# A change to a kernel

A Trainium2 kernel in raw Bass. Each change is traced through the code before it is run; then its result is given, and at the end why.

## The inputs

The reference program's inputs, by name, type and shape:

~~~text
x: float32 [128, 128, 256]
ctx_1024: float32 [128, 128, 256]
L0_attn_W_qkv: float32 [256, 768]
L0_attn_b_qkv: float32 [768]
L0_attn_W_proj: float32 [256, 256]
L0_attn_b_proj: float32 [256]
L0_xattn_Wi_w: float32 [8, 768]
L0_xattn_Wi_b: float32 [8]
L0_xattn_Wf_w: float32 [8, 768]
L0_xattn_Wf_b: float32 [8]
L0_xattn_gn_w: float32 [256]
L0_xattn_gn_b: float32 [256]
L0_ffn_W1: float32 [1024, 256]
L0_ffn_b1: float32 [1024]
L0_ffn_W2: float32 [256, 1024]
L0_ffn_b2: float32 [256]
L0_ffn_scale: float32 []
~~~

## The kernel

This version passes the check below. Parts that the changes do not touch are left out, as marked.

~~~python
from contextlib import ExitStack
import math
import numpy as np
import concourse.bass as bass
from concourse import mybir
F32 = mybir.dt.float32
BF16 = mybir.dt.bfloat16
F32R = mybir.dt.float32r
ACT = mybir.ActivationFunctionType
ALU = mybir.AluOpType
AX_X = mybir.AxisListType.X
P = 128
D = 256
S = 128
G = 4
# ... lines 16 to 21 stand in the diff
R = 4
CB = 4
U = D // CB
EPS = 1e-5
SCALE = (D // 16) ** -0.5
TAU = math.sqrt(HD)
# ... lines 28 to 34 left out
class Stage:
# ... lines 36 to 38 left out
    def on(self, it):
        return not isinstance(it, int) or self.first <= it <= self.last
class Counter:
    def __init__(self, handle, stage, per, base):
        self.h, self.stage, self.per, self.base = handle, stage, per, base
    def at(self, it, k):
        if isinstance(it, int) and it < self.stage.first:
            return self.base
        if isinstance(it, int) and it > self.stage.last:
            return self.base + self.stage.steps * self.per
        return it * self.per + (self.base + k - self.stage.first * self.per)
class Chain:
    def __init__(self, handle, per):
        self.h, self.per, self.total = handle, per, 0
    def start(self, it):
        self.it, self.k = it, 0
# ... lines 55 to 71 left out
def build(nc, x, ctx_in, W_qkv, b_qkv, W_proj, b_proj, Wi_w, Wi_b, Wf_w, Wf_b, gn_w, gn_b,
# ... lines 73 to 78 left out
    CROSS = Stage(1, NG)
    FFN = Stage(2, NG + 1)
    ctx = ExitStack()
    with ctx:
        def sb(name, shape, dt=F32):
            return ctx.enter_context(nc.sbuf_tensor(name, shape, dt))
# ... lines 85 to 87 left out
        def per_step(name, stage, per):
            c = Counter(sem(name), stage, per, 0 if stage is COMING else 1)
            if stage is not COMING:
                opened.append(c)
            return c
        def run(engine, step, chain=None):
# ... lines 94 to 112 left out
        WgT = sb("WgT", [P, 4, 32])
# ... lines 114 to 118 left out
        sel_g = sb("sel_g", [P, G, CB * R])
        bias_row = sb("bias_row", [P, 1])
        pick = sb("pick", [96, 32], BF16)
        ident_h = sb("ident_h", [P, P], BF16)
        later = sb("later", [P, P], BF16)
# ... lines 124 to 143 left out
        PT = sb("PT", [P, N])
        pxT = sb("pxT", [P, KD, N])
# ... lines 146 to 152 stand in the diff
        xg = sb("xg", [P, G, D])
        gate = sb("gate", [P, P])
# ... lines 155 to 161 left out
        parts = sb("parts", [99, 2, P], BF16)
        moving = sb("moving", [99, G * HEADS, P], BF16)
# ... lines 164 to 170 stand in the diff
        v32 = sb("v32", [P, G * HEADS])
        cden = sb("cden", [P, G * HEADS])
        harg = sb("harg", [P, G * HEADS])
        hrs0 = sb("hrs0", [P, G * HEADS])
        htmp = sb("htmp", [P, G * HEADS])
        hrs = sb("hrs", [P, G * HEADS])
# ... lines 177 to 182 left out
        Z = sb("Z", [P, KD, G, 32])
        tok = sb("tok", [P, S])
        Zo = sb("Zo", [P, KD, 32])
        E = sb("E", [P, 2, P])
        T = sb("T", [P, N])
        Ev = sb("Ev", [P, D])
# ... lines 189 to 199 left out
        def bank(name):
            return ctx.enter_context(nc.psum_tensor(name, [P, 512], F32))
        TAB = [bank("TA"), bank("TB")]
        UAB = [bank("UA"), bank("UB")]
        DD = bank("DD")
        QQ = bank("QQ")
        PV = bank("PV")
        GT = bank("GT")
        UP = UAB + [PV, TAB[1]]
        QKB = [TAB[0], QQ, GT, DD]
        DB = [DD, QQ]
# ... lines 211 to 213 left out
        w1n = [raw[:, 1024 * i:1024 * i + 1024].rearrange("p (q d) -> p q d", q=4) for i in range(2)]
        w2n = [raw[:, 2048 + 1024 * i:3072 + 1024 * i] for i in range(2)]
# ... lines 216 to 223 stand in the diff
        bp_b = sc[:, 0:D]
        RAWB = UAB + [PV, GT, DD, QQ] + UAB
# ... lines 226 to 239 left out
        blocks_loaded = per_step("blocks_loaded", SELF, HEADS * 16)
        e_loaded = per_step("e_loaded", CROSS, 16)
# ... lines 242 to 247 stand in the diff
        qT_mm = per_step("qT_mm", COMING, 2)
        gate_mm = per_step("gate_mm", CROSS, 1)
# ... lines 250 to 254 left out
        PT_mm = per_step("PT_mm", SELF, 1)
# ... lines 256 to 262 stand in the diff
        down_mm = per_step("down_mm", FFN, G)
# ... lines 264 to 272 left out
        QKs_ok = per_step("QKs_ok", CROSS, 8)
        h_ok = per_step("h_ok", FFN, KH)
        lnsig_ok = per_step("lnsig_ok", CROSS, 1)
        probs_ok = per_step("probs_ok", SELF, 1)
# ... lines 277 to 283 stand in the diff
        gT_ok = per_step("gT_ok", FFN, 1)
# ... lines 285 to 297 left out
        parts_ok = per_step("parts_ok", CROSS, 1)
# ... lines 299 to 305 stand in the diff
        x3_ok = per_step("x3_ok", CROSS, 1)
        ot_ok = per_step("ot_ok", FFN, G)
        xb_ok = per_step("xb_ok", SELF, 1)
        vc_ok = per_step("vc_ok", CROSS, 1)
# ... lines 310 to 317 left out
        row = lambda a: a.rearrange("(o n) -> o n", o=1).broadcast_to([P, a.shape[0]])
        def w1_turned(i):
            return RAWB[i][:, :].rearrange("p (r u c) -> p r u c", r=2, c=CB)
        def w1_parts(i):
            half = slice((i % 2) * 512, (i % 2) * 512 + 512)
            return [w[:, i // 2, half].rearrange("p (r c u) -> p r u c", r=2, c=CB) for w in (W1h, W1l)]
        block = ctx.enter_context(nc.Block())
        @block.sync
        def _(sp):
            def load(dst, src, signal=s_load):
                sp.dma_start(dst, src, allow_slow_non_contiguous=True).then_inc(signal, 16)
            sp.dma_start(xin[:, :, :], x_g[0]).then_inc(x_loaded.h, 16)
            load(wn, W_qkv.rearrange("(k p) e -> p k e", p=P), s_load_a)
            load(wp, W_proj.rearrange("(k p) o -> p k o", p=P), s_load_a)
# ... lines 332 to 338 left out
            for c in range(CB):
                load(b1c[64 * (c % 2):64 * (c % 2) + 64, c // 2:KH:2],
                     b1.rearrange("(r u c) -> u r c", r=R, c=CB)[:, :, c])
# ... lines 342 to 344 left out
            sp.wait_ge(s_zero, 1)
# ... lines 346 to 348 left out
            load(Ev[BIAS_ROW:BIAS_ROW + 1, :], b2.rearrange("(o n) -> o n", o=1), s_gbias)
            def e_rows(it):
                sp.wait_ge(up_mm.h, up_mm.at(it, KH))
                sp.wait_ge(xn_ok[2].h, xn_ok[2].at(it, 1))
                sp.dma_start(E[0::8, :, :], xn3[1:2 * R:2, :, :].rearrange("r b (j c) -> r b j c", j=2))\
                  .then_inc(e_loaded.h, 16)
            def t_rows(it):
                sp.wait_ge(t_ok.h, t_ok.at(it, 1))
                sp.wait_ge(up_mm.h, up_mm.at(it, 0))
                for b in range(G):
                    sp.dma_start(T[8 * b::32, b * S:(b + 1) * S], tok[32 * b:32 * b + R, :])\
                      .then_inc(t_loaded.h, 16)
            def ev_rows(it):
                sp.wait_ge(adapt_mm.h, adapt_mm.at(it, 0))
                for r in range(R):
                    for b in range(G):
                        sp.dma_start(Ev[8 * b + r::32, r * U:(r + 1) * U],
                                     xn3[9 + 2 * r:10 + 2 * r, b, :].rearrange("o (c u) -> o c u", c=CB))\
                          .then_inc(ev_loaded.h, 16)
            def step(it):
                if FFN.on(it):
                    t_rows(it)
# ... lines 371 to 376 stand in the diff
                if CROSS.on(it):
                    sp.wait_ge(parts_ok.h, parts_ok.at(it, 1))
                    for i in range(3):
                        sp.dma_start(moving[96 + i:97 + i, :, :], parts[32 * i:32 * i + 32, 1, :])\
                          .then_inc(moving_loaded.h, 16)
                if FFN.on(it):
                    ev_rows(it)
                if SELF.on(it):
                    sp.wait_ge(y_ok.h, y_ok.at(it, 1))
                    for h in range(HEADS):
                        sp.dma_start(ctx_blocks[32 * (h % 4):32 * (h % 4) + 32, h // 4, :, :],
                                     c_blocks[it][:, :, 32 * h:32 * h + 32]).then_inc(blocks_loaded.h, 16)
                if CROSS.on(it):
                    e_rows(it)
                if FFN.on(it):
                    sp.wait_ge(ot_ok.h, ot_ok.at(it, G))
                    sp.dma_start(o_g[it - 2], ot[:, :, :]).then_inc(stored.h, 16)
            run(sp, step)
            sp.wait_ge(x_loaded.h, x_loaded.at(LAST, 0))
            sp.wait_ge(e_loaded.h, e_loaded.at(LAST, 0))
            sp.wait_ge(ctx_loaded.h, ctx_loaded.at(LAST, 0))
            sp.wait_ge(stored.h, stored.at(LAST + 1, 0))
        @block.gpsimd
        def _(pool):
# ... lines 401 to 404 left out
            pool.memset(ident_h[:, :], 0.0)
            pool.memset(later[:, :], 0.0)
# ... lines 407 to 419 left out
            pool.affine_select(out=ident_h[:, :], in_=ident_h[:, :], compare_op=ALU.not_equal, fill=1.0,
                               base=0, pattern=[[-1, P]], channel_multiplier=1)
            pool.affine_select(out=later[:, :], in_=later[:, :], compare_op=ALU.is_ge, fill=-1e30,
                               base=0, pattern=[[1, P]], channel_multiplier=-1)
            v = centre[:, P:P + 4]
            pool.affine_select(out=v, in_=v, compare_op=ALU.not_equal, fill=1.0, base=1 - HD,
                               pattern=[[-HD, 4]], channel_multiplier=1)
            pool.memset(vc[:, :, HD - 1::HD], 1.0)
# ... lines 428 to 433 left out
                               base=-BIAS_ROW, pattern=[[-1, 1]], channel_multiplier=1)
            v = sel_g[:, :, :].rearrange("p b (c r) -> p b c r", c=CB)
            pool.affine_select(out=v, in_=v, compare_op=ALU.not_equal, fill=1.0, base=0,
                               pattern=[[-8, G], [-32, CB], [-1, R]], channel_multiplier=1)
            for t in (WgT, Z, Zo, E, T, Ev, em):
                pool.memset(t[tuple([slice(None)] * len(t.shape))], 0.0)
            pool.memset(gbias[:, :], 0.0).then_inc(s_zero, 1)
            pool.wait_ge(s_set_v, V_BIAS)
            def step(it):
                if CROSS.on(it):
# ... lines 444 to 447 left out
                    pool.tensor_tensor(xg[:, :, :], x2[:, :, :], gnb_b[:, :].unsqueeze(1).broadcast_to([P, G, D]),
                                       ALU.add).then_inc(xg_ok.h, 1)
                if SELF.on(it):
# ... lines 451 to 453 left out
                    pool.tensor_tensor(x2[:, :, :], xin[:, :, :], cvp[:, :].unsqueeze(1).broadcast_to([P, G, D]),
                                       ALU.add).then_inc(xb_ok.h, 1)
                if CROSS.on(it):
                    pool.wait_ge(ctx_loaded.h, ctx_loaded.at(it, 0))
                    pool.wait_ge(pv_mm.h, pv_mm.at(it, 0))
                    heads = ctxn[:, :, :].rearrange("p b (h d) -> p (b h) d", h=HEADS)
                    pool.tensor_tensor(vc[:, :, :].rearrange("p b (h d) -> p (b h) d", h=HEADS)[:, :, 0:HD - 1],
                                       heads[:, :, 0:HD - 1],
                                       heads[:, :, HD - 1:HD].broadcast_to([P, G * HEADS, HD - 1]),
                                       ALU.subtract).then_inc(vc_ok.h, 1)
                    for b in range(G):
                        pool.wait_ge(HT_ok.h, HT_ok.at(it, b + 1))
                        pool.tensor_tensor(Ng[:, b, :].rearrange("p (k n) -> p k n", k=2), HT[:, b % 2, :, 0:P],
                                           gnw_b[:, :].rearrange("p (k n) -> p k n", k=2), ALU.mult)\
# ... lines 468 to 470 left out
        def _(act):
            a = a_chain
            def ln_root(i, it):
                act.wait_ge(ve_ok[i].h, ve_ok[i].at(it, 1))
                a.link(act, act.activation(lv[i][:, :], ve[i][:, :], ACT.Ln))
                act.activation(rs0[i][:, :], lv[i][:, :], ACT.Exp, scale=-0.5).then_inc(rs0_ok[i].h, 1)
# ... lines 477 to 480 left out
            act.activation(rs0[0][:, :], lv[0][:, :], ACT.Exp, scale=-0.5).then_inc(rs0_ok[0].h, 1)
            def evac(it, mm, ok, banks, dst, free):
                for c in range(KD):
# ... lines 484 to 487 left out
                    act.activation(dst[:, c, :], banks[c][:, :], ACT.Copy).then_inc(ok.h, 1)
            def evac_xn1T(it):
                evac(it, xn1T_mm, xn1T_ok, TAB, xn1T, [score_mm])
            def evac_xn2T(it):
                for c in range(KD):
# ... lines 493 to 496 left out
                    act.activation(xn2T[:, c, :], DB[1 - c][:, :], ACT.Copy).then_inc(xn2T_ok.h, 1)
# ... lines 498 to 504 stand in the diff
            evac_qT(-1, 0)
            evac_qT(-1, 1)
            def step(it):
                a.start(it)
                if FFN.on(it):
                    for c in range(KD):
# ... lines 511 to 513 left out
                        act.activation(xn3T[:, c, :], (QQ, DD)[c][:, :], ACT.Copy).then_inc(xn3T_ok.h, 1)
                    for c in range(KD):
                        act.activation(xn3h[:, c, :], (QQ, DD)[c][:, :], ACT.Copy).then_inc(xn3h_ok.h, 1)
                if CROSS.on(it):
                    evac_xn2T(it)
                if FFN.on(it):
                    act.wait_ge(x3_ok.h, x3_ok.at(it, 0))
                    act.wait_ge(stored.h, stored.at(it, 0))
                    act.activation(ot[:, :, :], x3[:, :, :], ACT.Copy).then_inc(xf_ok.h, 1)
                if CROSS.on(it):
                    act.wait_ge(gate_ok.h, gate_ok.at(it, 1))
                    a.link(act, act.activation(gabs[:, :], gate[:, :], ACT.Abs))
                    a.link(act, act.activation(lsig[:, :], gabs[:, :], ACT.Exp, scale=-1.0))
                    act.activation(gabs[:, :], lsig[:, :], ACT.Ln, bias=1.0).then_inc(lnsig_ok.h, 1)
                if SELF.on(it):
                    act.wait_ge(score_mm.h, score_mm.at(it, 1))
                    act.wait_ge(rowterm_ok.h, rowterm_ok.at(it, 1))
                    for b in range(G):
                        ins = act.activation(sc[:, b * S:(b + 1) * S], TAB[0][:, b * S:(b + 1) * S], ACT.Identity,
                                             bias=rowterm[:, b:b + 1], scale=SCALE)
                    ins.then_inc(sc_ok.h, 1)
                if isinstance(it, int) and it == 0:
                    for i in range(4):
                        act.wait_ge(raw_mm, i + 1)
                        hi, _ = w1_parts(i)
                        act.activation(hi, w1_turned(i), ACT.Copy).then_inc(raw_hi, 1)
                if FFN.on(it):
                    act.preload_act_table(ACT.Gelu)
                def keep_qk(t):
                    act.wait_ge(qk_mm.h, qk_mm.at(it, t + 1))
# ... lines 544 to 551 stand in the diff
                        keep_qk(0)
                        keep_qk(1)
                    if FFN.on(it):
                        act.wait_ge(up_mm.h, up_mm.at(it, i + 1))
                        act.activation(hs_all[:, hc, :], UP[i % 4][:, :], ACT.Gelu, bias=b1c[:, hc:hc + 1])\
# ... lines 557 to 566 stand in the diff
                    act.wait_ge(ht_mm.h, ht_mm.at(it, max(b - 1, 0)))
                    act.activation(HS[:, b % 2, :], PB[b % 2][:, 0:D], ACT.Copy).then_inc(HS_ok.h, 1)
                def ht(b):
# ... lines 570 to 573 left out
                    act.activation(HT[:, b % 2, :, :].rearrange("p k n -> p (k n)"), PB[b % 2][:, 0:2 * (P + 4)], ACT.Copy).then_inc(HT_ok.h, 1)
# ... lines 575 to 577 left out
                def exps():
                    act.wait_ge(y_ok.h, y_ok.at(it, 1))
                    for b in range(G):
                        ins = act.activation(y[:, b * S:(b + 1) * S], y[:, b * S:(b + 1) * S], ACT.Exp,
                                             bias=nmx[:, b:b + 1], accum_out=psums[:, b:b + 1])
                    ins.then_inc(probs_ok.h, 1)
                def px_copy(m):
                    act.wait_ge(px_mm.h, px_mm.at(it, m + 1))
                    act.activation(pxT[:, m, :], TAB[m][:, :], ACT.Copy).then_inc(px_ok.h, 1)
                def PT_copy():
                    act.wait_ge(PT_mm.h, PT_mm.at(it, 1))
                    act.activation(PT[:, :], TAB[1][:, :], ACT.Copy).then_inc(PT_ok.h, 1)
                cross, own, coming = CROSS.on(it), SELF.on(it), COMING.on(it)
                if cross:
# ... lines 592 to 614 stand in the diff
                    ht(1)
                if own:
                    px_copy(1)
                if isinstance(it, int) and it == 0:
                    for i in range(4):
                        act.wait_ge(raw_mm, 5 + i)
                        act.activation(W2f[:, 2 * i:2 * i + 2, :],
# ... lines 622 to 630 stand in the diff
                    act.wait_ge(harg_ok.h, harg_ok.at(it, 1))
                    a.link(act, act.activation(htmp[:, :], harg[:, :], ACT.Ln))
                    act.activation(hrs0[:, :], htmp[:, :], ACT.Exp, scale=-0.5).then_inc(hrs0_ok.h, 1)
# ... lines 634 to 646 left out
        def _(dve):
            v = v_chain
            setup = [0]
            def done(ins):
                setup[0] += 1
                ins.then_inc(s_set_v, 1)
                dve.wait_ge(s_set_v, setup[0])
# ... lines 654 to 658 left out
            def ln_moments(i, link):
# ... lines 660 to 663 left out
                dve.tensor_scalar(mean[i][:, :], mean[i][:, :], 0.5, None, ALU.mult)
                dve.tensor_scalar(ve[i][:, :], ve[i][:, :], 1.0 / D, EPS, ALU.mult, ALU.add)
                link(dve.scalar_tensor_tensor(half_gap[i][:, :], half_gap[i][:, :], 0.25, half_gap[i][:, :],
                                              ALU.mult, ALU.mult))
# ... lines 668 to 673 left out
            def ln_apply(i, X, Xn):
                for b in range(G):
# ... lines 676 to 679 left out
                    ins = dve.tensor_scalar(dst, src, mean[i][:, b:b + 1], rs[i][:, b:b + 1], ALU.subtract, ALU.mult)
                ins.then_inc(xn_ok[i].h, 1)
            dve.wait_ge(x_loaded.h, 16)
            ln_stats(0, xin, done)
            dve.wait_ge(rs0_ok[0].h, 1)
            ln_scale(0, done)
            ln_apply(0, xin, xn1)
            dve.wait_ge(s_load_a, 16 * LOADS_A)
            done(dve.tensor_copy(bB, bcol[:, 2:6].rearrange("p (w k) -> p w k", w=2).unsqueeze(3)
                                 .broadcast_to([P, 2, KD, P])))
            done(dve.tensor_tensor(wgn[0:16, 0:D], wg3[:, D:2 * D], wg3[:, 2 * D:3 * D], ALU.add))
            n = 0
            for w in range(3):
                n += 1
                dve.wait_ge(s_set_pe, n)
                done(dve.tensor_copy(wT[:, w, :, :].rearrange("p k d -> p (k d)"), TAB[w % 2][:, :]))
            for k in range(KD):
                n += 1
                dve.wait_ge(s_set_pe, n)
                done(dve.tensor_copy(A_w[:, k, :], UAB[k][:, 0:D]))
            for k in range(KD):
                n += 1
                dve.wait_ge(s_set_pe, n)
                done(dve.tensor_copy(Wvp[:, k, :], UAB[k][:, 0:D]))
            n += 1
            dve.wait_ge(s_set_pe, n)
            done(dve.tensor_scalar(wrow[:, :], DD[:, 0:D], SCALE, None, ALU.mult))
            done(dve.tensor_tensor(cvp[:, :], DD[:, D:2 * D], bp_b, ALU.add))
            done(dve.tensor_copy(cq[:, :], QQ[:, 0:KD]))
            done(dve.tensor_scalar(c0[:, :], QQ[:, KD:KD + 1], SCALE, None, ALU.mult))
# ... lines 710 to 713 left out
            done(dve.tensor_reduce(own_g[:, :], sel_g[:, :, :], AX_X, ALU.add))
            done(dve.tensor_scalar(own_g[:, :], own_g[:, :], sc_b[:, 0:1], bias_row[:, 0:1], ALU.mult, ALU.add))
            dve.wait_ge(s_gbias, 16 * (2 * G + 1))
            done(dve.tensor_copy(WgT[:, :, 0:16], PV[:, 0:64].rearrange("p (k n) -> p k n", k=4)))
# ... lines 718 to 723 stand in the diff
            done(dve.tensor_scalar(last_dim[:, :], last_dim[:, :], -1.0, 1.0, ALU.mult, ALU.add))
            done(dve.tensor_tensor(centre[:, 0:P], centre[:, 0:P], ident[:, :], ALU.add))
            done(dve.tensor_scalar(centre[:, 0:P], centre[:, 0:P], last_dim[:, 0:1], None, ALU.mult))
            done(dve.tensor_copy(moving[0:96, :, :], pick[:, :].unsqueeze(2).broadcast_to([96, G * HEADS, P])))
            def row_terms(it, link):
                for b in range(G):
                    product = (sc, band_a)[b // 2][:, (b % 2) * D:(b % 2) * D + D]
                    ins = dve.tensor_tensor_reduce(product, xn1[:, b, :], wrow[:, :], 1.0, 0.0, ALU.mult, ALU.add,
# ... lines 732 to 734 left out
            assert setup[0] == SETUP_V, setup[0]
            def step(it):
                coming, own, cross, ffn = COMING.on(it), SELF.on(it), CROSS.on(it), FFN.on(it)
                v.start(it)
                link = lambda ins: v.link(dve, ins)
                if ffn:
                    dve.wait_ge(xn3T_ok.h, xn3T_ok.at(it, 2))
                    tokens = xn3T[:, :, :].rearrange("p k (b s) -> p k b s", b=G)
                    for k in range(KD):
                        ins = dve.tensor_scalar(Z[:, k, :, 0:R], tokens[:, k, :, 2:2 + 2 * R:2],
                                                sc_b[:, 0:1], None, ALU.mult)
                    ins.then_inc(z_ok.h, 1)
                    dve.wait_ge(gT_mm.h, gT_mm.at(it, 0))
                    dve.tensor_copy(Zo[:, :, :].rearrange("p k (b x) -> p k b x", b=G)[:, :, :, 0:R],
# ... lines 749 to 753 left out
                if ffn:
                    dve.wait_ge(gram_mm.h, gram_mm.at(it, 1))
                    dve.wait_ge(t_loaded.h, t_loaded.at(it, 0))
                    dve.tensor_copy(tok[:, :], GT[:, 0:S]).then_inc(t_ok.h, 1)
# ... lines 758 to 770 left out
                if cross:
# ... lines 772 to 779 left out
                    arg = v.mark(dve.tensor_tensor(em[0:32, :], am[:, 1, :], acs[:, P:2 * P], ALU.add))
                    neg = v.mark(dve.tensor_scalar(am[:, 1, :], am[:, 1, :], -1.0, None, ALU.mult))
                    dve.wait_ge(v.h, v.upto(arg))
                    dve.tensor_scalar(em[0:32, :], em[0:32, :], -25.0, None, ALU.max).then_inc(md_ok.h, 1)
                    dve.wait_ge(d_mm.h, d_mm.at(it, 0))
                    dve.wait_ge(v.h, v.upto(neg))
                    link(dve.tensor_copy(parts[0:32, :, :], am[:, :, :]))
                    link(dve.tensor_tensor(amr[:, :, :], am[:, :, :], parts[0:32, :, :], ALU.subtract))
                    link(dve.tensor_copy(am2[:, :, :], amr[:, :, :]))
                    dve.tensor_copy(parts[32:64, :, :], am2[:, :, :])
                    dve.tensor_tensor(parts[64:96, :, :], amr[:, :, :], am2[:, :, :], ALU.subtract)\
                       .then_inc(parts_ok.h, 1)
                if own:
# ... lines 793 to 799 left out
                    link(dve.scalar_tensor_tensor(band_a[:, :], band_b[:, :], 0.5, band_a[:, :], ALU.mult, ALU.add))
                    link(dve.scalar_tensor_tensor(y[:, :], band_a[:, :], 0.1, sc[:, :], ALU.max, ALU.mult))
                    link(dve.tensor_reduce(nmx[:, :], y[:, :].rearrange("p (b t) -> p b t", b=G), AX_X, ALU.max))
                    dve.tensor_scalar(nmx[:, :], nmx[:, :], -1.0, None, ALU.mult).then_inc(y_ok.h, 1)
# ... lines 804 to 813 left out
                def gT_copy():
                    dve.wait_ge(gT_mm.h, gT_mm.at(it, 1))
                    dve.wait_ge(adapt_mm.h, adapt_mm.at(it, 0))
                    dve.scalar_tensor_tensor(gT[:, :].rearrange("p (b s) -> p b s", b=G),
# ... lines 818 to 830 stand in the diff
                    dve.wait_ge(emT_ok.h, emT_ok.at(it, 1))
                    cd = cden[:, 8 * b:8 * b + 8].rearrange("p (e g) -> p e g", e=2)
                    sums = HT[:, b % 2, :, P:P + 4]
                    link(dve.scalar_tensor_tensor(cd, sums, -1.0,
                                                  emT[:, 8 * b:8 * b + 8].rearrange("p (e g) -> p e g", e=2),
                                                  ALU.mult, ALU.max))
                    dve.tensor_tensor(cd, cd, sums, ALU.max)
                    dve.wait_ge(sq_ok.h, sq_ok.at(it, b + 1))
                    dve.tensor_reduce(v32[:, 8 * b:8 * b + 8], sq[:, :].rearrange("p (h d) -> p h d", h=HEADS),
                                      AX_X, ALU.add).then_inc(hred_ok.h, 1)
                def add_x2(b):
# ... lines 842 to 844 left out
                    dve.scalar_tensor_tensor(x2[:, b, :], TAB[b // 2][:, (b % 2) * D:(b % 2) * D + D],
                                             rinv[:, b:b + 1], x2[:, b, :], ALU.mult, ALU.add).then_inc(x2_ok.h, 1)
# ... lines 847 to 850 left out
                if coming:
# ... lines 852 to 872 stand in the diff
                    head_sums(1)
                if own:
                    dve.wait_ge(blocks_loaded.h, blocks_loaded.at(it, HEADS * 16))
                    dve.wait_ge(qk_mm.h, qk_mm.at(it, 2))
                    dve.transpose(ctxT[:, :, :].rearrange("p k n -> p (k n)"),
                                  bands[:, :, :].rearrange("p k n -> p (k n)")).then_inc(ctxT_ok.h, 1)
# ... lines 879 to 886 stand in the diff
                    head_sums(2)
# ... lines 888 to 890 left out
                if cross:
# ... lines 892 to 894 left out
                    link(dve.scalar_tensor_tensor(cden[:, :], cden[:, :], EPS, cden[:, :], ALU.mult, ALU.mult))
                    dve.scalar_tensor_tensor(harg[:, :], v32[:, :], 1.0 / HD, cden[:, :], ALU.mult, ALU.add)\
# ... lines 897 to 900 left out
                if cross:
                    dve.wait_ge(hrs0_ok.h, hrs0_ok.at(it, 1))
                    link(dve.tensor_tensor(hrs[:, :], hrs0[:, :], hrs0[:, :], ALU.mult))
                    link(dve.tensor_tensor(hrs[:, :], hrs[:, :], harg[:, :], ALU.mult))
                    link(dve.tensor_scalar(hrs[:, :], hrs[:, :], -0.5, 1.5, ALU.mult, ALU.add))
                    link(dve.tensor_tensor(hrs[:, :], hrs[:, :], hrs0[:, :], ALU.mult))
                    dve.wait_ge(ng_ok.h, ng_ok.at(it, G))
                    heads = Ng[:, :, :].rearrange("p b (h d) -> p (b h) d", h=HEADS)
                    normed = v.mark(dve.tensor_tensor(heads, heads, hrs[:, :].unsqueeze(2).broadcast_to(
                        [P, G * HEADS, HD]), ALU.mult))
# ... lines 911 to 941 left out
        def _(pe):
# ... lines 943 to 1001 left out
            def turn_w1():
                pe.wait_ge(s_load, 16 * LOADS)
                pe.wait_ge(s_set_v, SETUP_V)
# ... lines 1005 to 1021 left out
            def step(it):
# ... lines 1023 to 1056 left out
                if ffn:
                    pe.wait_ge(z_ok.h, z_ok.at(it, 1))
                    for k in range(KD):
                        for b in range(G):
                            ins = pe.matmul(GT[32 * b:32 * b + 32, 0:S], Z[:, k, b, :],
                                            xn3T[:, k, b * S:(b + 1) * S], start=(k == 0), stop=(k == 1))
# ... lines 1063 to 1078 left out
                def up_adapter(j):
# ... lines 1080 to 1082 left out
                    for r in range(R):
                        pe.matmul(UP[r][:, :], E[32 * r:32 * r + 32, j, :], T[32 * r:32 * r + 32, :],
                                  start=False, stop=True).then_inc(up_mm.h, 1)
                def qk(t):
# ... lines 1087 to 1091 left out
                        pe.wait_ge(gate_ok.h, gate_ok.at(it, 1))
                    else:
# ... lines 1094 to 1104 stand in the diff
                for i in range(4):
# ... lines 1106 to 1120 left out
                def down(b):
# ... lines 1122 to 1125 left out
                    for i, k in enumerate(ORDER):
# ... lines 1127 to 1130 left out
                        ins = pe.matmul(OB[b][:, 0:D], hs_all[:, k, b * S:(b + 1) * S], W2f[:, k, :],
                                        start=(i == 0), stop=(i == KH - 1))
                    ins.then_inc(down_mm.h, 1)
                def low_rank():
                    pe.wait_ge(zo_ok.h, zo_ok.at(it, 1))
                    pe.wait_ge(QKs_ok.h, QKs_ok.at(it, 8))
                    pe.wait_ge(h_ok.h, h_ok.at(it, KH))
                    for k in range(KD):
                        for c in range(CB):
                            ins = pe.matmul(GT[32 * c:32 * c + 32, :], Zo[:, k, :], hs_all[:, KD * c + k, :],
                                            start=(k == 0), stop=(k == 1))
                    ins.then_inc(gT_mm.h, 1)
                def adapt(b):
                    if b == 0:
                        pe.wait_ge(gT_ok.h, gT_ok.at(it, 1))
# ... lines 1146 to 1176 stand in the diff
                    for k in range(2):
                        ins = pe.matmul(PB[b % 2][:, k * (P + 4):(k + 1) * (P + 4)], HS[:, b % 2, k * P:(k + 1) * P],
                                        centre[:, :], start=True, stop=True)
                    ins.then_inc(ht_mm.h, 1)
                def turn_em():
                    pe.wait_ge(em_ok.h, em_ok.at(it, 1))
                    pe.wait_ge(QKs_ok.h, QKs_ok.at(it, 8))
                    pe.wait_ge(gT_ok.h, gT_ok.at(it, 1))
                    pe.transpose(GT[:, 0:P], em[:, :], ident[:, :]).then_inc(em_mm.h, 1)
                def turn_probs():
                    pe.wait_ge(probs_ok.h, probs_ok.at(it, 1))
                    for b in range(G):
                        ins = pe.transpose(TAB[1][:, b * S:(b + 1) * S], y[:, b * S:(b + 1) * S], ident[:, :])
                    ins.then_inc(PT_mm.h, 1)
                def mix(m):
                    pe.wait_ge(PT_ok.h, PT_ok.at(it, 1))
                    for b in range(G):
                        ins = pe.matmul(TAB[m][:, b * S:(b + 1) * S], xn1[:, b, m * P:(m + 1) * P],
                                        PT[:, b * S:(b + 1) * S], start=True, stop=True)
                    ins.then_inc(px_mm.h, 1)
                def values(b):
                    pe.wait_ge(px_ok.h, px_ok.at(it, 2))
                    for k in range(KD):
                        ins = pe.matmul(TAB[b // 2][:, (b % 2) * D:(b % 2) * D + D], pxT[:, k, b * S:(b + 1) * S],
                                        Wvp[:, k, :], start=(k == 0), stop=(k == 1))
# ... lines 1202 to 1227 stand in the diff
                    turn_h(1)
# ... lines 1229 to 1237 stand in the diff
                    turn_h(2)
# ... lines 1239 to 1268 left out
            run(pe, step)
LOADS_A = 6
# ... lines 1271 to 1277 stand in the diff
    nc = bacc.Bacc("TRN2", target_bir_lowering=False, num_devices=1)
# ... lines 1279 to 1292 left out
~~~

## The check

Each version is built for the chip and then run in the instruction-level simulator with its race detector on. The run must end, and the outputs must be finite and agree with the reference within bounds. A version can fail by a data race, a semaphore race, a deadlock, NaN or inf, wrong values, a read of memory that it has not written, or a refusal by the build. The simulator fills memory that was never written with NaN and refuses most reads of bytes that still belong to an earlier tile.

## Change 1, to the kernel above

~~~diff
--- before.py
+++ after.py
@@ -16,6 +16,8 @@
 N = G * S
 KD = D // P
 HID = 1024
+H = S // 2
+CHUNKS = 3 * G // 2
 KH = HID // P
 HEADS = 8
 HD = D // HEADS
@@ -146,7 +148,8 @@
         x2 = sb("x2", [P, G, D])
         xn2 = sb("xn2", [P, G, D])
         xn2T = sb("xn2T", [P, KD, N])
-        QKs = sb("QKs", [P, G, HEADS, P])
+        QKs = sb("QKs", [P, G, 3 * CB, H])
+        vcs = sb("vcs", [P, G, P])
         ctxn = sb("ctxn", [P, G, D])
         ctxT = sb("ctxT", [P, KD, N])
         vc = sb("vc", [P, G, D])
@@ -164,7 +167,7 @@
         em = sb("em", [P, P])
         emT = sb("emT", [P, 32])
         dx = [qT[:, i, :] for i in range(2)]
-        C = sb("C", [P, 2, HEADS, P])
+        C = sb("C", [P, 4, HEADS, H])
         HS = sb("HS", [P, 2, D])
         HT = sb("HT", [P, 2, 2, P + 4])
         sq = sb("sq", [P, D])
@@ -216,8 +219,9 @@
         stage = QKs[:, :, :, :].rearrange("p a b c -> p (a b c)")
         wn = stage[:, 0:1536].rearrange("p (k e) -> p k e", k=KD)
         wT = stage[:, 1536:3072].rearrange("p (w k d) -> p w k d", w=3, k=KD)
-        wp = stage[:, 3072:3584].rearrange("p (k o) -> p k o", k=KD)
-        bB = stage[:, 3584:4096].rearrange("p (w k n) -> p w k n", w=2, k=KD)
+        spare = C[:, :, :, :].rearrange("p a b c -> p (a b c)")
+        wp = spare[:, 0:512].rearrange("p (k o) -> p k o", k=KD)
+        bB = spare[:, 512:1024].rearrange("p (w k n) -> p w k n", w=2, k=KD)
         bcol = sb("bcol", [P, 6])
         wgn = Ng[:, 0:2, :].rearrange("p a b -> p (a b)")
         wg3 = xn2T[:, :, :].rearrange("p a b -> p (a b)")[0:16, 0:3 * D]
@@ -242,6 +246,7 @@
         ev_loaded = per_step("ev_loaded", FFN, R * G * 16)
         stored = per_step("stored", FFN, 16)
         t_loaded = per_step("t_loaded", FFN, G * 16)
+        vcs_loaded = per_step("vcs_loaded", CROSS, 16)
         moving_loaded = per_step("moving_loaded", CROSS, 3 * 16)
         xn1T_mm = per_step("xn1T_mm", COMING, 2)
         xn2T_mm = per_step("xn2T_mm", CROSS, 2)
@@ -256,7 +261,7 @@
         px_mm = per_step("px_mm", SELF, 2)
         wv_mm = per_step("wv_mm", SELF, 2)
         em_mm = per_step("em_mm", CROSS, 1)
-        d_mm = per_step("d_mm", CROSS, 2 * G)
+        d_mm = per_step("d_mm", CROSS, CHUNKS)
         qk_mm = per_step("qk_mm", CROSS, 2)
         pv_mm = per_step("pv_mm", CROSS, G)
         ht_mm = per_step("ht_mm", CROSS, G)
@@ -277,7 +282,7 @@
         PT_ok = per_step("PT_ok", SELF, 1)
         px_ok = per_step("px_ok", SELF, 2)
         em_ok = per_step("em_ok", CROSS, 1)
-        dexp_ok = per_step("dexp_ok", CROSS, 2 * G)
+        dexp_ok = per_step("dexp_ok", CROSS, CHUNKS)
         HS_ok = per_step("HS_ok", CROSS, G)
         HT_ok = per_step("HT_ok", CROSS, G)
         sq_ok = per_step("sq_ok", CROSS, G)
@@ -299,7 +304,7 @@
         md_ok = per_step("md_ok", CROSS, 1)
         emT_ok = per_step("emT_ok", CROSS, 1)
         zo_ok = per_step("zo_ok", FFN, 1)
-        c_ok = per_step("c_ok", CROSS, 2 * G)
+        c_ok = per_step("c_ok", CROSS, CHUNKS)
         x2_ok = per_step("x2_ok", SELF, G)
         hred_ok = per_step("hred_ok", CROSS, G)
         harg_ok = per_step("harg_ok", CROSS, 1)
@@ -371,6 +376,9 @@
                 if COMING.on(it):
                     sp.wait_ge(xb_ok.h, xb_ok.at(it, 1))
                     sp.dma_start(xin[:, :, :], x_g[it + 1]).then_inc(x_loaded.h, 16)
+                if CROSS.on(it):
+                    sp.wait_ge(vc_ok.h, vc_ok.at(it, 1))
+                    sp.dma_start(vcs[H:P, :, :], vc[0:H, :, P:2 * P]).then_inc(vcs_loaded.h, 16)
                 if SELF.on(it):
                     sp.wait_ge(vc_ok.h, vc_ok.at(it, 1))
                     sp.dma_start(ctxn[:, :, :], c_g[it]).then_inc(ctx_loaded.h, 16)
@@ -498,7 +506,7 @@
             def evac_qT(it, m):
                 act.wait_ge(qT_mm.h, qT_mm.at(it, m + 1))
                 act.wait_ge(score_mm.h, score_mm.at(it, 1))
-                act.wait_ge(c_ok.h, c_ok.at(it, 2 * G))
+                act.wait_ge(c_ok.h, c_ok.at(it, CHUNKS))
                 act.activation(qT[:, m, :], TAB[m][:, :], ACT.Identity, bias=cq[:, m:m + 1]).then_inc(qT_ok.h, 1)
             evac_xn1T(-1)
             act.wait_ge(s_set_v, V_BIAS)
@@ -544,8 +552,8 @@
                     if t == 0:
                         act.wait_ge(c_ok.h, c_ok.at(it, 0))
                     for r in range(4):
-                        act.activation(QKs[:, 2 * t:2 * t + 2, r::4, :],
-                                       QKB[r][:, :].rearrange("p (b f i) -> p b f i", b=2, f=2), ACT.Copy)\
+                        act.activation(QKs[:, 2 * t:2 * t + 2, r::CB, :],
+                                       QKB[r][:, 0:6 * H].rearrange("p (b f i) -> p b f i", b=2, f=3), ACT.Copy)\
                             .then_inc(QKs_ok.h, 1)
                 for i, hc in enumerate(ORDER):
                     if i == 4 and CROSS.on(it):
@@ -557,10 +565,10 @@
                             .then_inc(h_ok.h, 1)
                 if FFN.on(it) and CROSS.on(it):
                     act.preload_act_table_set(EXP_SET)
-                def dexp(b, hf):
-                    act.wait_ge(d_mm.h, d_mm.at(it, 2 * b + hf + 1))
-                    act.wait_ge(c_ok.h, c_ok.at(it, max(2 * b + hf - 1, 0)))
-                    act.activation(dx[hf], DB[hf][:, :], ACT.Exp)\
+                def dexp(k):
+                    act.wait_ge(d_mm.h, d_mm.at(it, k + 1))
+                    act.wait_ge(c_ok.h, c_ok.at(it, max(k - 1, 0)))
+                    act.activation(dx[k % 2], DB[k % 2][:, :], ACT.Exp)\
                         .then_inc(dexp_ok.h, 1)
                 def hs(b):
                     act.wait_ge(pv_mm.h, pv_mm.at(it, b + 1))
@@ -592,23 +600,22 @@
                     act.wait_ge(md_ok.h, md_ok.at(it, 1))
                     act.activation(em[0:32, :], em[0:32, :], ACT.Exp, scale=-1.0, bias=lntau[0:32, :])\
                         .then_inc(em_ok.h, 1)
-                    dexp(0, 0)
-                    dexp(0, 1)
+                    dexp(0)
+                    dexp(1)
                 if coming:
                     ln_root(0, it)
                 if own:
                     exps()
                 if cross:
-                    dexp(1, 0)
+                    dexp(2)
                     hs(0)
-                    dexp(1, 1)
+                    dexp(3)
                     ht(0)
                 if own:
                     PT_copy()
                 if cross:
-                    dexp(2, 0)
                     hs(1)
-                    dexp(2, 1)
+                    dexp(4)
                 if own:
                     px_copy(0)
                 if cross:
@@ -622,9 +629,8 @@
                                        RAWB[4 + i][:, :].rearrange("p (k o) -> p k o", k=2), ACT.Copy)\
                             .then_inc(raw_hi, 1)
                 if cross:
-                    dexp(3, 0)
                     hs(2)
-                    dexp(3, 1)
+                    dexp(5)
                     ht(2)
                     hs(3)
                     ht(3)
@@ -718,6 +724,7 @@
             done(dve.tensor_copy(pick[32:64, :], pick[0:32, :]))
             done(dve.tensor_copy(pick[64:96, :], pick[0:32, :]))
             done(dve.memset(parts[96:99, 0, :], 1.0))
+            done(dve.tensor_copy(later[H:P, 0:H], later[0:H, 0:H]))
             for q in range(4):
                 done(dve.memset(centre[HD * q:HD * q + HD, HD * q:HD * q + HD], -1.0 / HD))
             done(dve.tensor_reduce(last_dim[:, :], centre[:, P:P + 4], AX_X, ALU.add))
@@ -818,13 +825,20 @@
                                              GT[:, :].rearrange("p (b s) -> p b s", b=G), bias_row[:, 0:1],
                                              own_g[:, :].unsqueeze(2).broadcast_to([P, G, S]),
                                              ALU.add, ALU.mult).then_inc(gT_ok.h, 1)
-                def weigh_qk(b, hf):
-                    k = 2 * b + hf
+                def weigh_qk(k):
+                    t, j = k // 3, k % 3
                     dve.wait_ge(dexp_ok.h, dexp_ok.at(it, k + 1))
-                    dve.wait_ge(QKs_ok.h, QKs_ok.at(it, 4 * (b // 2) + 4))
+                    dve.wait_ge(QKs_ok.h, QKs_ok.at(it, 4 * t + 4))
+                    if j == 1:
+                        dve.tensor_tensor(C[:, 2 + t, :, :].rearrange("p (b r) i -> p b (r i)", b=2),
+                                          dx[k % 2].rearrange("p (b x) -> p b x", b=2),
+                                          QKs[:, 2 * t:2 * t + 2, HEADS:HEADS + CB, :].rearrange("p b r i -> p b (r i)"),
+                                          ALU.mult).then_inc(c_ok.h, 1)
+                        return
+                    b = 2 * t + j // 2
                     dve.wait_ge(pv_mm.h, pv_mm.at(it, max(b - 1, 0)))
-                    dve.tensor_tensor(C[:, b % 2, 4 * hf:4 * hf + 4, :].rearrange("p h i -> p (h i)"), dx[hf],
-                                      QKs[:, b, 4 * hf:4 * hf + 4, :].rearrange("p h i -> p (h i)"), ALU.mult)\
+                    dve.tensor_tensor(C[:, b % 2, :, :].rearrange("p h i -> p (h i)"), dx[k % 2],
+                                      QKs[:, b, 0:HEADS, :].rearrange("p h i -> p (h i)"), ALU.mult)\
                         .then_inc(c_ok.h, 1)
                 def head_sums(b):
                     dve.wait_ge(HT_ok.h, HT_ok.at(it, b + 1))
@@ -852,21 +866,20 @@
                     dve.wait_ge(x_loaded.h, x_loaded.at(it, 16))
                     ln_stats(0, xin, link)
                 if cross:
-                    weigh_qk(0, 0)
-                    weigh_qk(0, 1)
+                    weigh_qk(0)
+                    weigh_qk(1)
                 if ffn:
                     gT_copy()
                 if coming:
                     dve.wait_ge(rs0_ok[0].h, rs0_ok[0].at(it, 1))
                     ln_scale(0, link)
                 if cross:
-                    weigh_qk(1, 0)
-                    weigh_qk(1, 1)
+                    weigh_qk(2)
+                    weigh_qk(3)
                     dve.wait_ge(em_mm.h, em_mm.at(it, 1))
                     dve.tensor_copy(emT[:, :], GT[:, 0:32]).then_inc(emT_ok.h, 1)
                     head_sums(0)
-                    weigh_qk(2, 0)
-                    weigh_qk(2, 1)
+                    weigh_qk(4)
                 if ffn:
                     o_out(0)
                 if cross:
@@ -879,8 +892,7 @@
                     dve.wait_ge(probs_ok.h, probs_ok.at(it, 1))
                     link(dve.reciprocal(rinv[:, :], psums[:, :]))
                 if cross:
-                    weigh_qk(3, 0)
-                    weigh_qk(3, 1)
+                    weigh_qk(5)
                 if coming:
                     apply0()
                 if cross:
@@ -1094,11 +1106,17 @@
                         pe.wait_ge(QKs_ok.h, QKs_ok.at(it, 4))
                     for b in range(2):
                         tok = slice((2 * t + b) * S, (2 * t + b + 1) * S)
+                        early, late = slice(tok.start, tok.start + H), slice(tok.start + H, tok.stop)
                         for f in range(2):
                             for r in range(4):
                                 lane = slice(32 * r, 32 * r + 32)
-                                ins = pe.matmul(QKB[r][:, (2 * b + f) * P:(2 * b + f + 1) * P],
-                                                ctxT[lane, f, tok], xn2T[lane, f, tok], start=True, stop=True)
+                                pe.matmul(QKB[r][:, (3 * b + f) * H:(3 * b + f + 1) * H],
+                                          ctxT[lane, f, tok], xn2T[lane, f, late], start=True, stop=True)
+                        for f in range(2):
+                            for r in range(4):
+                                lane = slice(32 * r, 32 * r + 32)
+                                ins = pe.matmul(QKB[r][H * f:H * f + H, (3 * b + 2) * H:(3 * b + 3) * H],
+                                                ctxT[lane, f, early], xn2T[lane, f, early], start=True, stop=True)
                     ins.then_inc(qk_mm.h, 1)
                 if cross:
                     turn_xn2(it)
@@ -1146,31 +1164,47 @@
                         pe.wait_ge(ev_loaded.h, ev_loaded.at(it, R * G * 16))
                     pe.matmul(OB[b][:, 0:D], gT[:, b * S:(b + 1) * S], Ev[:, :], start=False, stop=True,
                               skip_group_check=True).then_inc(adapt_mm.h, 1)
-                def decay(b, hf):
-                    k = 2 * b + hf
+                def decay(k):
+                    t, j = k // 3, k % 3
                     pe.wait_ge(dexp_ok.h, dexp_ok.at(it, max(k - 1, 0)))
                     if k == 0:
                         pe.wait_ge(QKs_ok.h, QKs_ok.at(it, 8))
                         pe.wait_ge(parts_ok.h, parts_ok.at(it, 1))
                         pe.wait_ge(moving_loaded.h, moving_loaded.at(it, 3 * 16))
-                    h0 = HEADS * b + 4 * hf
-                    pe.matmul(DB[hf][:, :], parts[:, 0, :], moving[:, h0:h0 + 4, :],
-                              start=True, stop=True)
-                    ins = pe.matmul(DB[hf][:, :], ident_h[:, :], later[:, :].unsqueeze(1).broadcast_to([P, 4, P]),
+                    bank = DB[k % 2]
+                    if j == 1:
+                        heads = moving[:, 2 * t * HEADS:(2 * t + 2) * HEADS, 0:H].rearrange(
+                            "p (b f r) i -> p f b r i", b=2, f=2)
+                        for f in range(2):
+                            pe.matmul(bank[H * f:H * f + H, :], parts[:, 0, 0:H], heads[:, f, :, :, :],
+                                      start=True, stop=True)
+                    else:
+                        b = 2 * t + j // 2
+                        pe.matmul(bank[:, :], parts[:, 0, :], moving[:, HEADS * b:HEADS * b + HEADS, H:P],
+                                  start=True, stop=True)
+                    mask = later[:, 0:H] if j == 1 else later[:, H:P]
+                    ins = pe.matmul(bank[:, :], ident_h[:, :], mask.unsqueeze(1).broadcast_to([P, HEADS, H]),
                                     start=False, stop=True, skip_group_check=True)
                     ins.then_inc(d_mm.h, 1)
                 def pv(b):
                     pe.wait_ge(HT_ok.h, HT_ok.at(it, max(b - 1, 0)))
-                    pe.wait_ge(c_ok.h, c_ok.at(it, 2 * b + 2))
+                    pe.wait_ge(c_ok.h, c_ok.at(it, 3 * (b // 2) + 2 + b % 2))
                     if b == 0:
                         pe.wait_ge(vc_ok.h, vc_ok.at(it, 1))
+                        pe.wait_ge(vcs_loaded.h, vcs_loaded.at(it, 16))
                     elif b == 1:
                         pe.wait_ge(h_ok.h, h_ok.at(it, 6))
                     bank = PB[b % 2]
                     for h in range(HEADS):
                         q = 32 * (h % 4)
-                        ins = pe.matmul(bank[q:q + 32, (h // 4) * P:(h // 4 + 1) * P], vc[:, b, HD * h:HD * h + HD],
-                                        C[:, b % 2, h, :], start=True, stop=True)
+                        pe.matmul(bank[q:q + 32, (h // 4) * P + H:(h // 4 + 1) * P], vc[:, b, HD * h:HD * h + HD],
+                                  C[:, b % 2, h, :], start=True, stop=True)
+                    for r in range(4):
+                        for f in range(2):
+                            half = slice(H * f, H * f + H)
+                            weights = vc[half, b, HD * r:HD * r + HD] if f == 0 else vcs[half, b, HD * r:HD * r + HD]
+                            ins = pe.matmul(bank[HD * r:HD * r + HD, f * P:f * P + H], weights,
+                                            C[half, 2 + b // 2, 4 * (b % 2) + r, :], start=True, stop=True)
                     ins.then_inc(pv_mm.h, 1)
                 def turn_h(b):
                     pe.wait_ge(HS_ok.h, HS_ok.at(it, b + 1))
@@ -1202,26 +1236,25 @@
                     if b % 2 == 1:
                         ins.then_inc(wv_mm.h, 1)
                 if cross:
-                    decay(0, 0)
-                    decay(0, 1)
+                    decay(0)
+                    decay(1)
                 if ffn:
                     down(0)
                     low_rank()
                 if cross:
-                    decay(1, 0)
+                    decay(2)
                     pv(0)
-                    decay(1, 1)
+                    decay(3)
                     turn_em()
                 if own:
                     turn_probs()
                 if cross:
                     turn_h(0)
-                    decay(2, 0)
                 if ffn:
                     adapt(0)
                 if cross:
                     pv(1)
-                    decay(2, 1)
+                    decay(4)
                 if own:
                     mix(0)
                 if cross:
@@ -1229,9 +1262,8 @@
                 if own:
                     mix(1)
                 if cross:
-                    decay(3, 0)
                     pv(2)
-                    decay(3, 1)
+                    decay(5)
                 if own:
                     values(0)
                 if cross:
@@ -1271,7 +1303,7 @@
 LOADS = 2 * KD + CB + 3
 V_WT = 7 + 2 + 1
 V_BIAS = V_WT + 2 + 2 + 2 + 4
-SETUP_V = V_BIAS + 2 + 1 + 2 + 1 + 8 + 1
+SETUP_V = V_BIAS + 2 + 1 + 1 + 2 + 1 + 8 + 1
 def kernel(**inputs):
     import concourse.bacc as bacc
     from concourse.bass_utils import run_bass_kernel_spmd
~~~

### Trace

1. The hunks in order:
   - `H = 64` and `CHUNKS = 6` are new.
   - `QKs` becomes [P,4,12,64], `vcs` [P,4,128] is new, and `C` becomes [P,4,8,64].
   - `wp` and `bB` move from the `QKs` view into a view of `C`.
   - Semaphore `vcs_loaded` is new. `d_mm`, `dexp_ok` and `c_ok` count 6 per step instead of 8.
   - SP gains a DMA from `vc` to `vcs`.
   - `evac_qT`, `keep_qk` and `dexp` are re-indexed, and the ACT order changes.
   - DVE setup copies a block of `later`. `weigh_qk` is re-indexed and reordered.
   - PE `qk`, `decay` and `pv` use half blocks and a new order. `SETUP_V` grows by 1.

2. Space and setup views. `QKs` falls from 4096 to 3072 words, `C` stays at 2048, and `vcs` adds 512, so the total shrinks by 2 KiB per partition. `wn` and `wT` end at 3072, exactly the new `QKs` size. `wp` and `bB` fill words 0 to 1023 of `C`. The first step write of `C` is `weigh_qk(0)` in step 1, after all setup. The definition of `raw` is left out and is not guessed at.

3. The setup copy. Does `later[0:H, 0:H]` get read before Pool fills it? Pool fills `later` before its `s_zero` increment. SP waits `s_zero` before the `s_gbias` load of `b2`, and DVE waits `s_gbias` at `16 * (2 * G + 1)` above the copy. That chain orders the read. One new `done` matches the one added `+ 1` in `SETUP_V`, and it falls after the `V_BIAS` point. The copied block holds the triangle for queries 0..63 against keys 0..63. The late mask, columns 64..127, is untouched.

4. Scores. With t=0, b=0, f=0, r=0, the late block fills `QKB[0]` columns 0:64 on 128 partitions. f=1 fills 64:128. The early block fills 128:192, head r on partitions 0..63 and head 4+r on 64..127. b=1 fills 192:384. `keep_qk` reads 0:384, all written, into `QKs` rows r, 4+r and 8+r. Do row tiles share a bank here? Lane r always writes `QKB[r]`, so each bank has one row tile.

5. Decay by hand.
   - k=0: t=0, j=0, b=0, late, `DB[0]`.
   - k=1: early, both batches, `DB[1]`.
   - k=2: b=1 late.
   - k=3: b=2 late.
   - k=4: early for b=2,3.
   - k=5: b=3 late.

   In the early chunk, `moving` rows group as (b f r), so `heads[:, f]` has free shape [2,4,64], 512 columns, as the bank has. `parts[:, 0, 0:H]` puts keys 0..63 on each half. The two start matmuls write partitions 0..63 and 64..127. The Trainium skill's PSUM page limits a first-matmul clear to the quadrants written, so the second does not clear the first's bits, and the mask matmul accumulates on both.

6. Weighing. The early `C[:, 2 + t]` is (b r) by i. `dx` is [2,256], and `QKs[:, 2t:2t+2, 8:12]` flattens to [2,256]. The index 4*(b%2)+r in `pv` agrees. `C` holds late slots 0,1 and early slots 2,3. For late b=2, `pv_mm.at(it, 1)` covers `pv(0)`, the earlier reader of slot 0. For the next step's early write, k=0 on the same queue has already waited for all four of the last step's `pv`.

7. Counts in `pv`: `3 * (b // 2) + 2 + b % 2` gives 2, 3, 5, 6. b=0 needs k=0,1; b=1 needs k=1,2; b=2 needs k=3,4; b=3 needs k=4,5. Each is covered. `decay(k)` waits for k-1 exponentials, so `dexp(k-2)` has left its bank. `dexp(k)` waits for k-1 products, so `dx[k % 2]` is free. `evac_qT` waits for all six.

8. The new DMA. It writes `vcs[64:128]` with heads 4..7 of early tokens. `pv` reads `vcs` only for f=1, half 64..128, so rows 0..63 are never needed. `vc_ok` follows Pool's wait on `pv_mm.at(it, 0)`, so last step's readers of `vcs` are finished. `pv(0)` waits `vcs_loaded` at 16, which also finishes the DMA's read of `vc` before Pool may rewrite it. There is one transfer per step and the next is ordered behind `pv`, so no two share the count. Can SP block? In the middle steps the following ctx load already waits on the same `vc_ok` value. In the last CROSS step Pool has only earlier work in front of it on the printed lines.

9. Order across queues.
   - PE: decay 0,1,2, `pv(0)`, decay 3, em, `turn_h(0)`, `pv(1)`, decay 4, `turn_h(1)`, `pv(2)`, decay 5.
   - ACT: dexp 0,1,2, `hs(0)`, dexp 3, `ht(0)`, `hs(1)`, dexp 4, `ht(1)`, `hs(2)`, dexp 5.
   - DVE: weigh 0..3, emT, `head_sums(0)`, weigh 4, `head_sums(1)`, weigh 5.

   `pv(1)` needs weigh 2, before emT. `pv(2)` needs weigh 4, which needs dexp 4, ahead of `hs(2)`, and `head_sums(0)`, which needs `ht(0)`. dexp 5 needs decay 5, after `pv(2)`. `pv(3)` needs weigh 5, after `head_sums(1)`, whose `ht(1)` precedes `hs(2)`. No cycle appears on these lines; where `sq_ok` is raised is left out.

10. `pv` geometry. The late output goes to columns f*128+64..f*128+127, the early one to f*128..f*128+63, on partitions 32r..32r+31. Together they fill the 256 columns that `hs` copies. The f=1 operands both start at partition 64 with 64 rows, a legal row position. Keys 64..127 do not reach early queries, so dropping them is exact.

11. A question remains on banks. For one r, f=0 uses array rows 0..63 and f=1 rows 64..127, back to back, and both write quadrant r of the same `PB` bank. The Trainium skill's PSUM page says different row tiles must not write one bank at once, and reports errors measured for it. Nothing printed separates the two beyond PE program order. The TensorE page says matmuls start and complete in program order, yet tiles overlap. This is a real hazard on silicon. Whether the check models overlap inside one engine's queue is not settled by the code; columns are disjoint, so no byte is contested.

12. Weighing: indices, counts, masks and queue order all close. The riskiest new access for data is the `vcs` read, closed by `pe.wait_ge(vcs_loaded.h, vcs_loaded.at(it, 16))`. The row-tile bank sharing in `pv` is the one open point and would appear as a bank conflict. The forecast is a pass, with that as the main reservation.

Verdict before the run: it passes the check (chance of passing: 69 in 100).

### Result

The version failed with a data race.

~~~text
PsumBankConflict: PSUM bank conflict (core 0): PE WRITE(PV) and the earlier PE WRITE(PV) both use PSUM bank 6, partitions 0-31, and nothing orders them: the earlier instruction is PE instruction #265 and engine PE is only synchronized with PE instructions through #254. PSUM collision: two Tensor Engine matmuls from different row tiles (stationary operands at SBUF partitions 0 and 64, tiling mode 64x32) write the same PSUM bank quadrant (partitions 0-31 and 0-31) without ordering. The PE array runs different row tiles of one tiling mode concurrently; on trn2 this is NRT error 1004 (PSUM_COLLISION) at 4 or more fp32 columns per matmul and silently wrong sums at 1-2 columns.
Prior Instruction I-2876 :  PE Matmult out=[dt.float32@PV_set:[[512, 32], [1, 64]]] in=[dt.float32@C_set+1024:[[2048, 64], [1, 64]], dt.float32@vc_set:[[1024, 64], [1, 32]]] start_tensor_calc=True stop_tensor_calc=True tile_size=(64, 32) tile_position=(0, 0) 
Current Instruction I-2877 :  PE Matmult out=[dt.float32@PV_set+128:[[512, 32], [1, 64]]] in=[dt.float32@C_set+132096:[[2048, 64], [1, 64]], dt.float32@vcs_set+32768:[[512, 64], [1, 32]]] start_tensor_calc=True stop_tensor_calc=True tile_size=(64, 32) tile_position=(64, 0) 
~~~

## Trying a fix

Step 11 found this: I-2876 is the `f == 0` matmul for `r = 0`, tile position (0, 0), and I-2877 its `f == 1` partner at (64, 0). Both write `PV` partitions 0-31. Synchronization reaches only #254, not #265; the repair tried here completes the `f == 0` tiles before any `f == 1` tile.

~~~diff
--- before.py
+++ after.py
@@ -265,4 +265,5 @@
         qk_mm = per_step("qk_mm", CROSS, 2)
         pv_mm = per_step("pv_mm", CROSS, G)
+        pv_half_mm = per_step("pv_half_mm", CROSS, G)
         ht_mm = per_step("ht_mm", CROSS, G)
         down_mm = per_step("down_mm", FFN, G)
@@ -1200,10 +1201,13 @@
                         pe.matmul(bank[q:q + 32, (h // 4) * P + H:(h // 4 + 1) * P], vc[:, b, HD * h:HD * h + HD],
                                   C[:, b % 2, h, :], start=True, stop=True)
-                    for r in range(4):
-                        for f in range(2):
+                    for f in range(2):
+                        for r in range(4):
                             half = slice(H * f, H * f + H)
                             weights = vc[half, b, HD * r:HD * r + HD] if f == 0 else vcs[half, b, HD * r:HD * r + HD]
                             ins = pe.matmul(bank[HD * r:HD * r + HD, f * P:f * P + H], weights,
                                             C[half, 2 + b // 2, 4 * (b % 2) + r, :], start=True, stop=True)
+                        if f == 0:
+                            ins.then_inc(pv_half_mm.h, 1)
+                            pe.wait_ge(pv_half_mm.h, pv_half_mm.at(it, b + 1))
                     ins.then_inc(pv_mm.h, 1)
                 def turn_h(b):
~~~

The last `f == 0` matmul raises `pv_half_mm`, and PE waits for `b + 1` before the first `f == 1` matmul, so both row tiles are ordered in all four quadrants. `G` increments per step match four `pv` calls, and `pv_mm` still marks the last matmul. Beyond the counter's opening increment, the wait needs only earlier PE work, so it adds no cycle. Risks are the extra semaphore, likely opened like its neighbours in left-out lines, and a later fault that the stop hid. Chance of passing: 85 in 100.

The patched version passed the check.

The run confirms that a PE wait between the `f == 0` and `f == 1` matmuls ends the conflict with no deadlock or wrong value; the patched version was not run on a chip. The patch cures the fault and keeps the half blocks. It gives up the overlap of the two row tiles, and its one wait per `pv(b)` also orders pairs in different quadrants, which did not need it.

## Why change 1 failed

The deciding rule is on the Trainium skill's PSUM page and in the message: different row tiles of one tiling mode may not write one bank quadrant unordered. Before the change, `vc[:, b, HD * h:HD * h + HD]` and `C[:, b % 2, h, :]` spanned all 128 partitions, so `pv` had one row tile and queue order sufficed.

A chip would be expected to fail too: each matmul has 64 columns, and both sources give error 1004 from 4 columns up (not run).

The trace in hindsight. Step 11 met the pair, cited the right rule and then left it open: "Whether the check models overlap inside one engine's queue is not settled by the code; columns are disjoint, so no byte is contested." Two assumptions stood unchecked there. The check runs with its race detector on, and the result counts this PSUM bank conflict as a data race. The PSUM page also goes by bank × quadrant, and gives a measured error for two TensorE writes from different row tiles. The program order that step weighed is no protection, since the TensorE page has row tiles starting about 4 ns apart. `half = slice(H * f, H * f + H)` beside `bank[HD * r:HD * r + HD, ...]` showed the conflict before the run.

Step 10 called f=1 "a legal row position" without asking which bank the other position writes. Step 12 kept the bank sharing as its main reservation and still forecast a pass. The counts of steps 2, 5 and 7 hold on recount, and step 4 asked the row-tile question rightly for `QKB[r]`. The patched version passed with those counts unchanged.

To carry over. When a matmul is split so that its operands start at different SBUF row positions, list each row tile's output bank and 32-partition quadrant. Writes from two row tiles of one mode to the same quadrant of the same bank need ordering between them, even with disjoint columns.
